# A change to a kernel

A Trainium2 kernel in raw Bass. Each change is traced through the code before it is run; then its result is given, and at the end why.

## The kernel

This version passes the check below. Parts that the changes do not touch are left out, as marked.

~~~python
from contextlib import ExitStack
import numpy as np
import concourse.bass as bass
from concourse import mybir
ALU=mybir.AluOpType; ACT=mybir.ActivationFunctionType; AX=mybir.AxisListType
F32=mybir.dt.float32; I32=mybir.dt.int32; U32=mybir.dt.uint32; BF16=mybir.dt.bfloat16
P=128; D=64; M=16384; NT=M//P; EPS=1e-5
HALVES=[(0,slice(0,D)),(1,slice(D,P))]
GI=16
AI=32
T=256; C=64; NC=T//C; LANES=2; ITERS=64//2//LANES
DECAY=-0.6065306597126334
PE_STEPS="xg h0 proj glin vtok zz ss BKt At gtk bon G1 G2 L p2 x2 p4 x4 p8 x8 EE MKV E2 Z0 Z1 W W1T Sp0 O0 U1 Sp1 O1 U2 Sp2 O2 U3 O3 yT wo".split()
# ... lines 14 to 23 stand in the diff
NE=262144; EC=NE//P
RC=EC
CW=64; NCH=RC//CW; NB=3; FPC=2
OOB=float(1<<20)
BIG=1e30
ROW=24
KBIAS=0x20000000
LOC=11; XL=7
class Lane:
    def __init__(self,banks,pe,act,dve,first):
        self.ps=banks; self.pe=pe; self.act=act; self.dve=dve; self.first=first
def merge_at(j,half):
    start=sum(14+i for i in range(1,j))
    return (start+1+(half*(1+j)))%2
def network():
    steps=[("x",1<<b,1<<lv if lv<LOC else 0) for lv in range(1,LOC+1) for b in range(lv-1,-1,-1)]
    for j in range(1,XL+1):
        steps+=[("sign",j,0),("move",2*j-1,0)]+[("x",16<<b,0) for b in range(j-1,-1,-1)]
# ... lines 42 to 48 stand in the diff
        sem=lambda n: ctx.enter_context(nc.semaphore(n))
        dram=lambda n,s,d=F32: nc.dram_tensor(n,s,d,kind="Internal").ap()
        xTd=dram("xT_d",(32*D,512)); tbl=dram("node_table",(M,ROW)); yd=dram("expert_out",(M,4*D))
        keys_d=dram("sorted_keys",(NE,)); sort_d=dram("sort_exchange",(NE,)); piv_d=dram("row_pivots",(P,RC//64)); first_d=dram("row_firsts",(P,))
        ep_d=dram("end_positions",(M+1,)); ad_e=dram("edge_dst_terms",(NE,4)); sums_d=dram("sums_sorted",(NE,ROW))
        H=sb("h_res",[P,NT,D]); ident=sb("ident",[P,P]); ones_f=sb("ones_f",[P,P])
        A0=0; C0=12164; D0=31620; TOTAL=42300; S0=TOTAL-2*RC
        arena=sb("arena",[P,TOTAL])
        def bump(off,end):
            at=[off]
            def take(shape,dt=F32):
                n=int(np.prod(shape)); n=n if dt!=BF16 else (n+1)//2
                v=arena[:,at[0]:at[0]+n]; at[0]+=n
                assert at[0]<=end,(at[0],end)
                if dt!=F32: v=v.bitcast(dt)
                if len(shape)==2: v=v.rearrange("p (a b) -> p a b",b=shape[1])
                if len(shape)==3: v=v.rearrange("p (a b c) -> p a b c",b=shape[1],c=shape[2])
                return v
            take.at=at
            return take
        PS=[pt(f"bank{k}",[P,512]) for k in range(8)]
        zero_b=sb("zero_b",[P,P],BF16); rowp_f=sb("rowp_f",[P,1]); rowp_i=sb("rowp_i",[P,1],I32); rowbase=sb("rowbase",[P,1])
        sgn_i=sb("sign_bits",[P,8],I32); sgn=sb("signs",[P,8]); sgm=sb("sign_changes",[P,8])
        thr=sb("node_thresholds",[P,NT],I32); frow=sb("row_firsts_all",[P,P]); piv=sb("pivots",[P,RC//64]); prevk=sb("previous_row_last",[P,1])
        r1=sb("search_a",[P,NT]); r2=sb("search_b",[P,NT]); r3=sb("search_c",[P,NT]); idx1=sb("pivot_row_idx",[P,NT],I32); idx2=sb("key_block_idx",[P,NT],I32)
        endp=sb("end_pos",[P,NT]); startp=sb("start_pos",[P,NT]); none_=sb("no_edges",[P,NT]); sidx=sb("start_idx",[P,NT],I32); eidx=sb("end_idx",[P,NT],I32)
        zrow=sb("zero_word",[1,1]); rowk=sb("row_flags",[P,8]); rowi=sb("row_ints",[P,8],I32); fidx=sb("first_end_idx",[P,1],I32); didx=sb("first_dst_idx",[P,1],I32)
# ... lines 76 to 82 stand in the diff
        s_sd=sem("sort_block_ready"); s_st=sem("sort_block_stored"); s_sl=sem("sort_block_loaded")
        s_ks=sem("keys_stored"); s_fr=sem("row_firsts_loaded"); s_i2=sem("search_indices_ready"); s_l2=sem("pivots_gathered"); s_l3=sem("blocks_gathered")
        s_eps=sem("end_positions_ready"); s_ep=sem("end_positions_stored"); s_epl=sem("start_positions_loaded"); s_zf=sem("zeros_for_terms_ready"); s_zs=sem("terms_zeroed")
        s_gi=sem("gather_indices_ready"); s_ads=sem("dst_terms_scattered"); s_adl=sem("dst_terms_loaded"); s_d0=sem("first_dst_gathered")
        s_gat=[sem(f"gathered_{k}") for k in range(NB)]; s_sum=sem("sums_ready"); s_sst=[sem(f"sums_stored_{k}") for k in range(NB)]
        s_xa=sem("exp_arguments_ready"); s_xd=sem("exp_done"); s_ct=sem("carry_ready"); s_cp=sem("carry_transposed"); s_ca=sem("carry_exp_arguments"); s_ce=sem("carry_exp_done")
        s_fg=sem("first_ends_gathered"); s_fw2=sem("first_ends_ready"); s_fs=sem("first_ends_scattered"); s_eg=[sem(f"ends_gathered_{g}") for g in range(NT//32)]
        s_na=sem("node_exp_arguments"); s_ne=sem("node_exp_done")
# ... lines 91 to 94 left out
        lora=front([2,P]); bg=front([D]); wo=front([2,D])
        cols=front([len(COLS)]); rows=front([5,D])
        onesblk=front([P])
        tab=front([2,2*D]); tm=front([2,D]); tst=front([4])
        embT=front([256])[0:D]; w1T=front([D])[0:D]; w2T=front([D])[0:D]; tb1=front([1])[0:D]; hT=front([256])[0:D]
# ... lines 100 to 103 left out
        s_tv=sem("table_variance")
        early=bump(front.at[0],S0); dst_i=early([EC],I32); src_i=early([EC],I32)
        L=[]
        for l in range(LANES):
            B=Lane(PS[4*l:4*l+4],sem(f"pe_step_{l}"),sem(f"act_step_{l}"),sem(f"dve_step_{l}"),1); L.append(B)
            B.ld=sem(f"tokens_loaded_{l}"); B.tk=front([512],I32)
# ... lines 110 to 119 left out
        s_w=sem("weights_loaded"); s_c=sem("masks_ready"); s_cb=sem("masks_copied"); s_prep=sem("weights_ready");
        s_t=sem("table_matmul"); s_ta=sem("table_act"); s_tt=sem("table_ready"); s_out=sem("out_stored"); s_z=sem("zeros_ready"); s_g=sem("pool_chain")
        col=lambda n: cols[:,COLS.index(n):COLS.index(n)+1]
        STEPS=dict(pe=PE_STEPS,act=ACT_STEPS,dve=DVE_STEPS)
        def mk(eng,me):
            def wait(l,i,*names):
                for e,st,sm in (("pe",PE_STEPS,L[l].pe),("act",ACT_STEPS,L[l].act),("dve",DVE_STEPS,L[l].dve)):
                    at=[st.index(nm.split(":")[1]) for nm in names if nm.split(":")[0]==e]
                    if at: eng.wait_ge(sm,i*len(st)+max(at)+(2 if e=="dve" else 1))
                if me=="pe": nc.tensor.ldweights(zero_b[:,:],tile_position=(0,0))
            return wait
        def c4(t): return t.rearrange("p (c t) -> p c t",c=4)
# ... lines 132 to 138 stand in the diff
        iot=sb("iota8",[P,8]); iot_i=sb("iota8_i",[P,8],I32); mk_i=sb("mask_iota",[P,2],I32); mkf=sb("mask_iota_f",[P,2])
        eps=sb("eps",[P,1])
        xn=bump(C0,D0)([NT,D])
        sq=bump(C0+8192,D0)([NT,D])
        lst=sb("ln_stat",[P,4,NT])
# ... lines 144 to 154 stand in the diff
            B.PT=take([4,P]); B.mx=take([8]); B.rs=take([8]); B.o=take([D]); B.oT=take([P])
        GL=lanes("gat",2,4,first=1); take=bump(C0+8192,D0)
        for B in GL:
            B.xs=take([4,D]); B.xT=take([512]); B.tm=take([4,16])
        YL=lanes("ffn1",2,4,first=1); take=bump(D0,D0+5130)
        for B in YL:
            B.xT=take([512]); B.hT=take([2,512]); B.ys=take([2,512])
        s_xst=[sem("xT_stored_0"),sem("xT_stored_1")]; s_tst=[sem("table_stored_0"),sem("table_stored_1")]
        s_xld=[sem("xT_loaded_0"),sem("xT_loaded_1")]; s_yst=[[sem(f"y{q}_stored_{l}") for l in range(2)] for q in range(2)]
        s_fw=sem("layer0_weights_loaded"); s_w2=sem("layer1_weights_loaded"); s_one=sem("ones_rows_ready")
        def need(eng,B,steps,i,*names,gate=False):
            for e,sm in (("pe",B.pe),("act",B.act),("dve",B.dve)):
                at=[steps[e].index(nm.split(":")[1]) for nm in names if nm.split(":")[0]==e]
                if at: eng.wait_ge(sm,i*len(steps[e])+max(at)+1+(B.first if e=="dve" else 0))
        def ended(eng,L,steps,iters):
            for B in L:
                for e,sm in (("pe",B.pe),("act",B.act),("dve",B.dve)):
                    eng.wait_ge(sm,iters*len(steps[e])+(B.first if e=="dve" else 0))
        def four(t): return t.rearrange("p (a b) -> p a b",a=4)
        fin=sb("final_rows",[P,3,16])
# ... lines 175 to 184 left out
        s_th=sem("gate_difference_ready"); s_tw=sem("gate_tanh_ready"); s_yl=[sem("y_loaded_0"),sem("y_loaded_1")]; s_yu=sem("y_used"); s_fn=sem("tokens_ready"); s_fv=sem("final_variance"); s_fl=sem("final_log"); s_fr2=sem("final_rstd")
        s_fin=sem("final_rows_loaded"); s_ya=sem("y_added")
# ... lines 187 to 192 left out
        def _(sp):
            sp.dma_start(dst_i, edges[1].rearrange("(p c) -> p c",p=P)).then_inc(s_ld,16)
            sp.dma_start(src_i, edges[0].rearrange("(p c) -> p c",p=P)).then_inc(s_ld,16)
            sp.dma_start(fin[:,:,:],fin_d).then_inc(s_fin,16)
# ... lines 197 to 211 left out
            with nc.allow_non_contiguous_dma(reason="one word per row"):
                sp.dma_start(first_d.unsqueeze(1),piv[:,0:1]).then_inc(s_ks,16)
            sp.dma_start(ep_d[0:1].unsqueeze(0),zrow[:,:]).then_inc(s_ep,16)
            sp.wait_ge(s_ks,48)
            sp.dma_start(frow[:,:],first_d.unsqueeze(0).broadcast_to((P,P))).then_inc(s_fr,16)
            with nc.allow_non_contiguous_dma(reason="one word per row"):
                sp.dma_start(prevk[1:P,:],keys2[0:P-1,RC-1:RC]).then_inc(s_fr,16)
# ... lines 219 to 227 stand in the diff
            with nc.allow_non_contiguous_dma(reason="node order"):
                sp.dma_start(ep_d[1:M+1].rearrange("(t q) -> q t",q=P),endp[:,:]).then_inc(s_ep,16)
                sp.wait_ge(s_ep,32)
                sp.dma_start(startp[:,:],ep_d[0:M].rearrange("(t q) -> q t",q=P)).then_inc(s_epl,16)
# ... lines 232 to 234 left out
            sp.dma_start(ad_e.rearrange("(p a b) f -> p a (b f)",p=P,a=16),zfill.unsqueeze(1).broadcast_to((P,16,512))).then_inc(s_zs,16)
            with sp.Fori(0,GI) as i:
                for l in range(2):
                    need(sp,GL[l],G_STEPS,i,"act:xTs")
                    sp.dma_start(x4[:,bass.ds(i*2+l,1),:],GL[l].xT[0:D].unsqueeze(1)).then_inc(s_xst[l],16)
                    need(sp,GL[l],G_STEPS,i,"dve:rd")
                    sp.dma_start(t4[:,bass.ds((i*2+l)*4,4),:],nodeG[:,bass.ds((i*2+l)*4,4),:]).then_inc(s_tst[l],16)
            ended(sp,GL,G_STEPS,GI)
            for l in range(2): sp.wait_ge(s_xst[l],16*GI); sp.wait_ge(s_tst[l],16*GI)
            def y_load(i):
                for l in range(2):
                    if i: need(sp,YL[l],Y_STEPS,i-1,"pe:h3")
                    sp.dma_start(YL[l].xT[0:D].unsqueeze(1),x4[:,i*2+l:i*2+l+1,:]).then_inc(s_xld[l],16)
            def y_store(i):
                for q in range(2):
                    for l in range(2):
                        need(sp,YL[l],Y_STEPS,i,f"dve:b{q}")
                        sp.dma_start(y4[:,(i*2+l)*4:(i*2+l)*4+4,q,:],four(YL[l].ys[:,q,:])).then_inc(s_yst[q][l],16)
            y_load(0)
            sp.wait_ge(s_ads,16*NT)
# ... lines 255 to 261 left out
            for q in range(2):
                for l in range(2): sp.wait_ge(s_yst[q][l],16*GI)
            yv=yd.rearrange("(n p) f -> p n f",p=P)
            def y_in(i,first):
                for b in range(2):
                    if not first: sp.wait_ge(s_yu,2*i+b-1)
                    sp.dma_start(yb[b],yv[:,bass.ds((i*2+b)*8,8),:]).then_inc(s_yl[b],16)
# ... lines 269 to 272 left out
            sp.dma_start(out.rearrange("(n p) f -> p n f",p=P), H[:,:,:]).then_inc(s_out,16)
            sp.wait_ge(s_out,16)
        @block.gpsimd
        def _(pool):
            G=nc.gpsimd; n=[0]
            def lk(ins):
                n[0]+=1; ins.then_inc(s_g,1); pool.wait_ge(s_g,n[0])
# ... lines 280 to 287 left out
            G.memset(ones_f[:,:],1.0).then_inc(s_mc,1)
            pool.wait_ge(s_mc,1)
            lk(G.memset(raw[:,:,:],0.0))
            lk(G.memset(graw[:,:,:],0.0)); lk(G.memset(wo[:,:,:],0.0)); G.memset(lora[:,:,:],0.0).then_inc(s_z,1)
# ... lines 292 to 307 left out
            G.memset(zfill,0.0).then_inc(s_zf,1)
            pool.wait_ge(s_i2,1)
            for t in range(NT):
                G.indirect_dma_start(out=land2[:,t,:],out_offset=None,in_=piv_d,in_offset=bass.IndirectOffsetOnAxis(ap=idx1[:,t:t+1],axis=0)).then_inc(s_l2,16)
            pool.wait_ge(s_i2,2)
            for t in range(NT):
                G.indirect_dma_start(out=land3[:,t,:],out_offset=None,in_=keysb,in_offset=bass.IndirectOffsetOnAxis(ap=idx2[:,t:t+1],axis=0)).then_inc(s_l3,16)
            pool.wait_ge(s_gi,1); pool.wait_ge(s_zs,16)
            for i in range(GI):
                for l in range(2):
                    need(pool,GL[l],G_STEPS,i,"dve:rd")
                    for t in range((i*2+l)*4,(i*2+l)*4+4):
                        G.indirect_dma_start(out=ad_e,out_offset=bass.IndirectOffsetOnAxis(ap=sidx[:,t:t+1],axis=0),
                            in_=nodeG[:,t,20:24],in_offset=None,bounds_check=NE-1,oob_is_err=False).then_inc(s_ads,16)
            ended(pool,GL,G_STEPS,GI)
            for l in range(2): pool.wait_ge(s_tst[l],16*GI)
            G.indirect_dma_start(out=dst0,out_offset=None,in_=tbl,in_offset=bass.IndirectOffsetOnAxis(ap=didx[:,0:1],axis=0)).then_inc(s_d0,16)
# ... lines 325 to 337 left out
        def _(pe):
            mm=lambda o,a,b,st=True,sp_=True: nc.tensor.matmul(o,a,b,start=st,stop=sp_,skip_group_check=True)
# ... lines 340 to 349 left out
            def it(i):
                def step(fn):
                    for l in range(LANES):
                        B=L[l]
                        r=fn(l,B,lambda *n: wait(l,i,*n))
                        r.then_inc(B.pe,1)
                def xg(l,B,w):
# ... lines 357 to 362 left out
                def h0(l,B,w):
# ... lines 364 to 368 left out
                def proj(l,B,w):
# ... lines 370 to 396 left out
                def each(o,a,b,l,B):
# ... lines 398 to 522 left out
                def wof(l,B,w):
                    w("act:yTs")
                    for t in range(2):
                        r=mm(B.ps[0][:,T+t*P:T+(t+1)*P],B.yT[:,t*P:(t+1)*P],wo[:,:,:].rearrange("p h d -> p (h d)"))
                    return r
                step(wof)
            idh=i64
# ... lines 530 to 567 stand in the diff
                    for B in AL:
                        need(pe,B,A_STEPS,i,*names)
                        fn(B).then_inc(B.pe,1)
                def xT(B):
                    pe.wait_ge(B.dve,i*len(A_STEPS["dve"])+1)
                    return mm(B.ps[0][0:D,0:P],B.xs,ident[:,:])
                step(xT,"act:xs")
                def qkv(B):
# ... lines 576 to 596 left out
            with pe.Fori(0,GI) as i:
                def step(fn,*names):
                    for B in GL:
                        need(pe,B,G_STEPS,i,*names)
                        fn(B).then_inc(B.pe,1)
                def xT(B):
                    for t in range(4): r=mm(B.ps[0][0:D,t*P:(t+1)*P],B.xs[:,t,:],ident[:,:])
                    return r
# ... lines 605 to 611 left out
                def h(e,B): return mm(B.ps[e%2][:,:],lw1[0:D,e,:],B.xT[0:D])
                def y(e,B):
                    for t in range(4): r=mm(four(B.ps[2+e//2][:,:])[:,t,(e%2)*D:(e%2+1)*D],B.hT[:,e%2,t*P:(t+1)*P],lw2[:,e,:])
                    return r
# ... lines 616 to 629 left out
            nc.tensor.transpose(PS[1][:,32:52],cM[0:20,0:P],ident[0:20,0:20]).then_inc(s_cp,1)
        @block.scalar
        def _(act):
            A=nc.scalar
            act.wait_ge(s_t,1)
            A.activation(hT[:,:],L[0].ps[0][0:D,0:256],ACT.Relu,bias=tb1[:,0:1]).then_inc(s_ta,1)
            for k in range(2):
# ... lines 637 to 639 left out
                A.activation(tst[:,0:2],tst[:,0:2],ACT.Exp,scale=-0.5).then_inc(s_ta,1)
# ... lines 641 to 643 left out
            for l in range(LANES): act.dma_start(L[l].tk[:,:],xr[l:l+1,:].broadcast_to((P,512))).then_inc(L[l].ld,16)
            def it(i):
                def step(fn,*need):
                    for l in range(LANES):
                        wait(l,i,*need)
                        fn(L[l]).then_inc(L[l].act,1)
                step(lambda B:A.copy(B.h0[:,:,:],B.ps[1][:,0:T].rearrange("p (c t) -> p c t",c=4)),"pe:h0")
                for l in range(LANES):
                    wait(l,i,"dve:oneh")
                    act.dma_start(L[l].tk[:,:],xr[bass.ds((i+1)*LANES+l,1),:].broadcast_to((P,512))).then_inc(L[l].ld,16)
# ... lines 654 to 690 left out
            def norm_act(k):
                for c in range(2):
                    h=slice(c*D,(c+1)*D)
                    nl[0]+=1; act.wait_ge(s_la,nl[0])
                    A.activation(sq[:,h,:],xn[:,h,:],ACT.Square).then_inc(s_lb,1)
                    nl[0]+=1; act.wait_ge(s_la,nl[0])
                    A.activation(lst[:,2,h],lst[:,1,h],ACT.Ln,scale=1.0/D,bias=eps[:,0:1]).then_inc(s_lc,1)
# ... lines 698 to 715 stand in the diff
                def step(fn,*names):
                    for l,B in enumerate(AL):
                        need(act,B,A_STEPS,i,*names)
                        fn(B,l).then_inc(B.act,1)
                def xs(B,l):
                    return A.copy(B.xs.unsqueeze(1),xn[:,bass.ds(i*4+l,1),:])
                step(xs)
# ... lines 723 to 731 left out
            def gat(i,first):
                def step(fn,*names):
                    for l,B in enumerate(GL):
                        need(act,B,G_STEPS,i,*names)
                        fn(B,l).then_inc(B.act,1)
                step(lambda B,l:A.copy(B.xs,xn[:,bass.ds((i*2+l)*4,4),:]))
                def xTs(B,l):
# ... lines 739 to 748 left out
            for j in range(NCH):
                for i in range(FPC*j,min(FPC*j+FPC,GI)):
                    for u in range(4):
                        for B in YL:
                            need(act,B,Y_STEPS,i,f"pe:h{u}")
                            A.activation(B.hT[:,u%2,:],B.ps[u%2][:,:],ACT.Gelu,bias=lb1[:,u:u+1]).then_inc(B.act,1)
# ... lines 755 to 760 left out
            for g in range(NG):
# ... lines 762 to 765 left out
                A.activation(F.st[:,2,:],F.st[:,1,:],ACT.Ln,scale=1.0/16,bias=eps[:,0:1]).then_inc(s_fl,1)
                act.wait_ge(s_fl,g+1)
                A.activation(F.st[:,3,:],F.st[:,2,:],ACT.Exp,scale=-0.5).then_inc(s_fr2,1)
                act.wait_ge(s_th,g+1)
                A.activation(F.dd,F.dd,ACT.Tanh,scale=0.5).then_inc(s_tw,1)
        @block.vector
        def _(dve):
            V=nc.vector; n=[0]
            def lk(ins):
                n[0]+=1; ins.then_inc(s_v,1); dve.wait_ge(s_v,n[0])
# ... lines 776 to 816 left out
            h0=tab[:,:,D:2*D]; xl=tab[:,:,0:D]
            lk(V.tensor_tensor(h0,L[0].ps[1][:,0:2*D].rearrange("p (v d) -> p v d",v=2),bc(0),ALU.add))
            def norm(dst,k):
                lk(V.tensor_reduce(tst[:,2:4],h0,AX.X,ALU.add))
                lk(V.tensor_scalar(tst[:,2:4],tst[:,2:4],1.0/D,None,ALU.mult))
                lk(V.tensor_tensor(dst,h0,tst[:,2:4].unsqueeze(2).broadcast_to((P,2,D)),ALU.subtract))
                lk(V.tensor_tensor(tm[:,:,:],dst,dst,ALU.mult))
                lk(V.tensor_reduce(tst[:,2:4],tm[:,:,:],AX.X,ALU.add))
                V.tensor_scalar(tst[:,2:4],tst[:,2:4],1.0/D,EPS,ALU.mult,ALU.add).then_inc(s_tv,1)
                dve.wait_ge(s_ta,3+2*k)
                lk(V.tensor_tensor(dst,dst,tst[:,0:2].unsqueeze(2).broadcast_to((P,2,D)),ALU.mult))
# ... lines 828 to 839 left out
            def exchange(d,up):
# ... lines 841 to 845 left out
                else:
                    x,y=(t.rearrange("p (g u b w d) -> p g u b w d",u=2,b=up//(2*d),w=2,d=d) for t in (x,y))
                    for u in range(2):
                        V.tensor_tensor(y[:,:,u,:,0,:],x[:,:,u,:,0,:],x[:,:,u,:,1,:],ALU.max if u else ALU.min)
                        last=V.tensor_tensor(y[:,:,u,:,1,:],x[:,:,u,:,0,:],x[:,:,u,:,1,:],ALU.min if u else ALU.max)
# ... lines 851 to 888 left out
            def it(i):
                def step(fn,*need):
                    for l in range(LANES):
                        wait(l,i,*need)
                        fn(L[l],l).then_inc(L[l].dve,1)
# ... lines 894 to 940 left out
                step(lambda B,l:V.tensor_tensor(H[:,bass.ds((i*LANES+l)*4,4),:].rearrange("p (h t) d -> p h t d",t=2),B.ps[0][:,T:2*T].rearrange("p (t h d) -> p h t d",t=2,h=2),B.h0[:,:,:].rearrange("p (h t) d -> p h t d",t=2),ALU.add),"pe:wo","act:h0s")
            for i in range(ITERS): it(i)
            while at[0]<SORT: sort_step()
            for l in range(LANES):
                dve.wait_ge(L[l].ld,16*(ITERS+1))
                dve.wait_ge(L[l].pe,ITERS*len(PE_STEPS)); dve.wait_ge(L[l].act,ITERS*len(ACT_STEPS)); dve.wait_ge(L[l].dve,ITERS*len(DVE_STEPS)+1)
            lk(V.memset(eps[:,:],EPS))
# ... lines 948 to 954 stand in the diff
                    V.scalar_tensor_tensor(out=dst[:,h,:],in0=row(0),scalar=-1.0/D,in1=src[:,h,:],op0=ALU.mult,op1=ALU.add).then_inc(s_la,1)
# ... lines 956 to 1012 stand in the diff
            lk(V.tensor_scalar(mk_i[:,0:1],mk_i[:,0:1],6,None,ALU.logical_shift_right))
            lk(V.tensor_copy(mkf[:,:],mk_i[:,:]))
            V.tensor_scalar(hmask,iot[:,:],mkf[:,1:2],None,ALU.is_equal)
            V.tensor_scalar(vmask,iot[:,0:2],mkf[:,0:1],None,ALU.is_equal)
            for B in AL:
                V.memset(B.xT[D:D+1],1.0); V.memset(B.oT[D:D+1],1.0)
# ... lines 1019 to 1023 left out
            def prepare(i):
                ki=K[0].bitcast(I32); kd=K[1].bitcast(I32)
                if i==13:
                    dve.wait_ge(s_l2,16*NT)
# ... lines 1028 to 1032 left out
                if i==24:
                    dve.wait_ge(s_l3,16*NT)
# ... lines 1035 to 1068 left out
            for i in range(AI):
                prepare(i)
                def step(fn,*names):
                    for l,B in enumerate(AL):
                        need(dve,B,A_STEPS,i,*names)
                        fn(B,l).then_inc(B.dve,1)
# ... lines 1075 to 1084 left out
                def hh(B,l):
                    v=H[:,bass.ds(i*4+l,1),:]
                    return V.tensor_tensor(v,v,B.ps[0][:,448:512].unsqueeze(1),ALU.add)
# ... lines 1088 to 1091 left out
            with dve.Fori(0,GI) as i:
                def step(fn,*names):
                    for l,B in enumerate(GL):
                        need(dve,B,G_STEPS,i,*names)
                        if not names[1:]: dve.wait_ge(B.dve,i*len(G_STEPS["dve"])+1)
                        fn(B,l).then_inc(B.dve,1)
# ... lines 1098 to 1106 left out
            def bias1(i):
                for q in range(2):
                    for l,B in enumerate(YL):
# ... lines 1110 to 1112 left out
                        V.tensor_tensor(v(B.ys[:,q,:]),v(B.ps[2+q][:,:]),b4(lb2[:,2*q:2*q+2,:].rearrange("p a b -> p (a b)")),ALU.add).then_inc(B.dve,1)
            head=lambda f: f//4 if f<16 else f-16
            for j in range(NCH):
# ... lines 1116 to 1120 left out
                for f in range(4):
                    last=V.tensor_tensor_scan(adx[:,cs,f],cont[:,cs],adx[:,cs,f],0.0 if j==0 else adx[:,c0-1,f:f+1],ALU.mult,ALU.add)
# ... lines 1123 to 1127 left out
                for f in range(4):
                    last=V.tensor_tensor_scan(mm_[:,1:CW+1,f],neg[:,cs],ee[:,:,f],carry[:,1-b,20+f:21+f],ALU.add,ALU.max)
# ... lines 1130 to 1132 left out
                V.tensor_tensor(xe[:,0],xe[:,0],mm_[:,1:CW+1,:],ALU.subtract).then_inc(s_xa,1)
# ... lines 1134 to 1138 left out
                for f in range(20):
                    last=V.tensor_tensor_scan(R[:,:,f],xe[:,0,:,head(f)],R[:,:,f],carry[:,1-b,f:f+1],ALU.mult,ALU.add)
# ... lines 1141 to 1147 left out
            V.tensor_copy(rowx[:,2,:],rowk[:,6:7].broadcast_to((P,20))).then_inc(s_ct,1)
# ... lines 1149 to 1155 left out
            V.tensor_tensor(cT[0:20,3,:],cT[0:20,3,:],cM[0:20,1:P+1],ALU.subtract).then_inc(s_ca,1)
            dve.wait_ge(s_ce,1)
            lk(V.tensor_tensor(cT[0:20,4,:],cT[0:20,4,:],cT[0:20,0,:],ALU.mult))
            V.tensor_tensor_scan(cS[0:20,1:P+1],cT[0:20,3,:],cT[0:20,4,:],0.0,ALU.mult,ALU.add).then_inc(s_ct,1)
# ... lines 1160 to 1165 left out
            V.tensor_tensor(fixw[:,1,:],crow[:,1,16:20],fixw[:,1,:],ALU.subtract).then_inc(s_ca,1)
            dve.wait_ge(s_ce,2)
            f4=lambda t: t.rearrange("p (g e) -> p g e",e=4); w4=lambda k: fixw[:,k,:].unsqueeze(2).broadcast_to((P,4,4))
            for k,t in ((0,fixr),(1,crow[:,0,:])):
                V.tensor_tensor(f4(t[:,0:16]),f4(t[:,0:16]),w4(k),ALU.mult)
                last=V.tensor_tensor(t[:,16:20],t[:,16:20],fixw[:,k,:],ALU.mult)
            lk(last)
            V.tensor_tensor(fixr[:,0:20],fixr[:,0:20],crow[:,0,:],ALU.add).then_inc(s_fw2,1)
            dve.wait_ge(s_fin,16)
            for g in range(NG):
# ... lines 1176 to 1185 left out
                V.tensor_tensor(F.nx[:,1],esf[:,ts,:],F.den,ALU.subtract).then_inc(s_na,1)
# ... lines 1187 to 1199 left out
                V.tensor_reduce(F.st[:,1,:],F.asq,AX.X,ALU.add).then_inc(s_fv,1)
# ... lines 1201 to 1211 left out
                V.tensor_tensor(F.dd,F.m8[:,:,0],F.m8[:,:,1],ALU.subtract).then_inc(s_th,1)
# ... lines 1213 to 1221 left out
                for u in range(GT//8):
                    k=g*(GT//8)+u; b=k%2
                    dve.wait_ge(s_yl[b],16*(k//2)+16)
                    V.tensor_tensor(ey(yt),ey(yb[b]),F.wf4[:,u*8:u*8+8,:].unsqueeze(3).broadcast_to((P,8,4,D)),ALU.mult).then_inc(s_yu,1)
                    dve.wait_ge(s_yu,k+1)
                    lk(V.tensor_tensor(yt[:,:,0:2*D],yt[:,:,0:2*D],yt[:,:,2*D:4*D],ALU.add))
                    lk(V.tensor_tensor(yt[:,:,0:D],yt[:,:,0:D],yt[:,:,D:2*D],ALU.add))
# ... lines 1229 to 1235 stand in the diff
    from concourse import mybir as _mybir
    from concourse.bass_utils import run_bass_kernel_spmd as _run
    a={k:_np.asarray(v) for k,v in q.items()}
    two=lambda w: _np.concatenate([w,w],0)
    c=lambda w: w.reshape(-1,1)
    rep=lambda v: _np.broadcast_to(v,(128,)+v.shape)
    aug=lambda w,b: _np.concatenate([w,b[None]],0)
    part=lambda p: {n[len(p):]:v for n,v in a.items() if n.startswith(p)}
    tok,g,f,t,m=part('L0_tok_'),part('L0_attn_'),part('L0_ffn_'),part('L1_attn_'),part('L1_ffn_')
    ins=dict(x=_np.concatenate([a['x'],_np.zeros((4,256),a['x'].dtype)]),embT=tok['emb_table'].T,w1T=tok['W1'][:,:64].T,tb1=c(tok['b1']),w2T=tok['W2'].T,
        rows=rep(_np.stack([tok['b2'],tok['gamma'],tok['beta'],g['gn_w'],g['gn_b']])),
# ... lines 1247 to 1253 stand in the diff
    nc = _bacc.Bacc("TRN2", target_bir_lowering=False, num_devices=1)
    arrays, args = {}, []
    for name in _NAMES:
        v = _np.ascontiguousarray(ins[name])
        arrays[f"in_{name}_dram"] = v
        args.append(nc.dram_tensor(f"in_{name}_dram", v.shape, _mybir.dt.from_np(v.dtype), kind="ExternalInput").ap())
    args.append(nc.dram_tensor("out_dram", (16384, 64), _mybir.dt.float32, kind="ExternalOutput").ap())
# ... lines 1261 to 1263 left out
~~~

## The check

Each version is built for the chip and then run in the instruction-level simulator with its race detector on. The run must end, and the outputs must be finite and agree with the reference within bounds. A version can fail by a data race, a semaphore race, a deadlock, NaN or inf, wrong values, a read of memory that it has not written, or a refusal by the build. The simulator fills memory that was never written with NaN and refuses most reads of bytes that still belong to an earlier tile. The race detector takes semaphore waits and drains, with what follows from them, as order. Queue order serves between TensorE's matmuls and transposes, except in the row-tile case below; on another engine it does not order a compute instruction's write after an earlier compute instruction's read, whatever the distance. It also counts as data races, when nothing orders them, two engines on one PSUM bank and 32-partition quadrant, reads included; two matmuls from different row tiles of one tiling mode into one bank and quadrant; and two Pool instructions in which different Q7 cores both read or both write the same 16 partitions, the cores being counted from each operand's start partition. A wait on an engine's compute instruction covers its earlier compute instructions. Most reads of SBUF or PSUM bytes last written under another tensor's name are refused, padding included.

## Change 1, to the kernel above

~~~diff
--- before.py
+++ after.py
@@ -14,10 +14,6 @@
 ACT_STEPS="h0s xs V th za sgt tw ta sq e1 e2 e3 lnk rn BKs Ats gts bons p2s p4s p8s EEs MKVs E2s Z0s W1Ts S1 S2 S3 Os osq lnv rstd yTs".split()
 DVE_STEPS="oneh sg w cs cm a kq ssm kn A R b0 B t1 kp K rk g1 g2 l o d1 d2 d4 d8 Z1 W U1 U2 U3 mu oc var on gw gb bv ob og h".split()
 COLS="b_w b_a k_k k_a r_k mr mw mk mv ma mg b_w2 b_a2 nk_a".split()
-F_STEPS=dict(
-    pe=["xT","lg","h0","h1"]+[s for e in range(8) for s in ([f"y{e}",f"h{e+2}"] if e<6 else [f"y{e}"])]+["wT","bias"],
-    act=["xTs","lgs","th"]+[f"g{e}" for e in range(8)]+["wTs"],
-    dve="xg xb mx mi mf dd w1 w2 q0 q1 q0w q1w wf".split()+[f"{s}{p}" for p in range(4) for s in ("ym","ya","yb")]+["ab","h"])
 A_STEPS=dict(pe="xT qkv sc PT pv oT pj".split(), act="xs xTs q ex PTs oTs".split(), dve="kb vb mx sb sm rc on h".split())
 G_STEPS=dict(pe="xT hg".split(), act="xs xTs hgs".split(), dve="ms rs md rd".split())
 Y_STEPS=dict(pe=["h0","h1","y0","h2","y1","h3","y2","y3"], act=[f"g{e}" for e in range(4)], dve=["b0","b1"])
@@ -42,7 +38,7 @@
         steps+=[("move",2*j,0)]+[("x",1<<b,0) for b in range(LOC-1,-1,-1)]
     return steps
 def prog(nc, x, embT_d, w1T_d, tb1_d, w2T_d, rows_d, proj_d, wv_d, ag_d, lora_d, bg_d, wo_d, cols_d,
-         gam_d, wr_d, w1_d, b1_d, w2_d, b2_d, qkv_d, proj1_d, wg_d, att_d, lw1_d, lb1_d, lw2_d, lb2_d, fin_d, edges, out):
+         gam_d, wr_d, br_d, w1_d, b1_d, w2_d, b2_d, qkv_d, proj1_d, wg_d, att_d, lw1_d, lb1_d, lw2_d, lb2_d, fin_d, edges, out):
     with ExitStack() as ctx:
         sb=lambda n,s,d=F32: ctx.enter_context(nc.sbuf_tensor(n,s,d))
         pt=lambda n,s,d=F32: ctx.enter_context(nc.psum_tensor(n,s,d))
@@ -76,7 +72,7 @@
         sorting=bump(S0,TOTAL); K=[sorting([RC]),sorting([RC])]
         late=bump(A0,C0); gidx=late([RC],I32); cont=late([RC]); neg=late([RC]); nodeG=late([NT,ROW]); zfill=late([512]); esf=late([NT,4])
         rowx=late([3,20]); crow=late([2,20]); fixr=late([ROW]); fixw=late([2,4]); dst0=late([ROW]); cT=late([5,P]); cM=late([P+1]); cS=late([P+1])
-        land2=bump(A0,C0)([NT,32]); land3=bump(A0,C0)([NT,64]); same=bump(3*RC,C0)([RC])
+        land2=bump(D0,TOTAL)([NT,32]); land3=bump(A0,C0)([NT,64]); same=bump(3*RC,C0)([RC])
         strm=bump(C0,D0); adx=strm([RC,4]); rch=strm([NB*CW,ROW]).rearrange("p (s c) f -> p s c f",s=NB)
         ee=strm([CW,4]); mm_=strm([CW+1,4]); xe=strm([2*CW,4]).rearrange("p (k c) f -> p k c f",k=2); carry=strm([2,ROW])
         s_ld=sem("edges_loaded"); s_const=sem("constants_ready"); s_v=sem("dve_step"); s_key=sem("keys_ready")
@@ -132,7 +128,7 @@
         halves=HALVES
         s_mc=sem("layer_masks_ready")
         con=bump(D0+4400,S0)
-        fgam=con([2,D]); fwr=con([8]); fw1=con([8,P]); fb1=con([8]); fw2=con([8,D]); fb2=con([D])
+        fgam=con([2]); fwr=con([8]); fbr=con([8]); fw1=con([8,P]); fb1=con([8]); fw2=con([8,D]); fb2=con([D]); i2=con([D])
         con2=bump(D0+5130,S0)
         aw=con2([3*D]); ap=con2([D]); hmask=con2([8]); vmask=con2([2])
         gw=con2([16]); gatt=con2([2,16]); lw1=con2([4,P]); lb1=con2([4]); lw2=con2([4,D]); lb2=con2([4,D])
@@ -144,11 +140,19 @@
         s_la=sem("norm_to_act"); s_lb=sem("norm_from_act"); s_lc=sem("norm_log")
         def lanes(pref,n,banks,first=0):
             return [Lane(PS[l*banks:(l+1)*banks],sem(f"{pref}_pe_{l}"),sem(f"{pref}_act_{l}"),sem(f"{pref}_dve_{l}"),first) for l in range(n)]
-        FL=lanes("ffn0",2,4); take=bump(C0+8192,D0)
-        for B in FL:
-            B.xs=take([4,D]); B.xT=take([512]); B.hT=take([2,512]); B.lg=take([4,8]); B.mx=take([4,8])
-            B.mi=take([4,8],U32); B.mf=take([4,2]); B.dm=take([1]); B.dd=take([4]); B.w12=take([4,2])
-            B.q=take([2,32]); B.wf=take([4,8]); B.tmp=take([4,2,D]); B.acc=take([4,D]); B.wTs=take([512])
+        big=bump(A0,C0); xTa=big([NT//2,P]); sel=big([8,P])
+        take=bump(C0+8192,D0)
+        GC=NT//2; lgs=take([GC,8]); t8=take([GC,8]); q0=take([GC,8]); q1=take([GC,8]); lg2=take([GC,8])
+        m1=take([GC]); m2=take([GC]); i1=take([GC]); dd0=take([GC]); w12=take([2,GC]); iom=take([8]); pm_i=take([1],I32); pm=take([1])
+        wfa=take([NT+4,8]); gT=take([8,512])
+        FL=[]
+        for l in range(2):
+            B=Lane(PS[4*l:4*l+4],None,None,None,0); FL.append(B)
+            B.hT=big([2,512]); B.hS=take([2,512]); B.oT=take([512])
+            B.h,B.g,B.y,B.bk=(sem(f"ffn0_{n}_{l}") for n in ("hidden","gates_spread","summed","turned_back"))
+            B.ge,B.ev,B.mu,B.ha=(sem(f"ffn0_{n}_{l}") for n in ("gelu","sum_copied","gated","added"))
+        s_xn=sem("ffn0_norm_half"); s_xt=sem("ffn0_turned"); s_xs=sem("ffn0_turned_copied"); s_lg=sem("ffn0_logits"); s_gd=sem("ffn0_gate_difference"); s_gt=sem("ffn0_gate_tanh")
+        s_gw=sem("ffn0_gates"); s_wt=sem("ffn0_gates_turned"); s_ws=sem("ffn0_gates_copied"); s_fc=sem("ffn0_constants"); NK=NT//8
         AL=lanes("attn1",4,2,first=1); take=bump(C0+8192,D0)
         for B in AL:
             B.xs=take([D]); B.xT=take([P]); B.Q=take([P]); B.K=take([8,D]); B.V=take([2,D]); B.E=take([8,D])
@@ -219,9 +223,9 @@
             for l in range(LANES):
                 sp.wait_ge(L[l].ld,16*(ITERS+1))
                 sp.wait_ge(L[l].dve,ITERS*len(DVE_STEPS)+1); sp.wait_ge(L[l].pe,ITERS*len(PE_STEPS)); sp.wait_ge(L[l].act,ITERS*len(ACT_STEPS))
-            for dst,src in [(fgam[:,:,:],gam_d),(fwr[0:D+1],wr_d),(fw1[0:D],w1_d),(fb1[:,:],b1_d),(fw2[:,:,:],w2_d),(fb2[0:8],b2_d)]:
+            for dst,src in [(fgam,gam_d),(fwr,wr_d),(fbr,br_d),(fw1,w1_d),(fb1,b1_d),(fw2,w2_d)]+[(fb2[32*k:32*k+8],b2_d) for k in range(4)]:
                 sp.dma_start(dst,src).then_inc(s_fw,16)
-            ended(sp,FL,F_STEPS,GI)
+            for B in FL: sp.wait_ge(B.ha,NK); sp.wait_ge(B.y,8*NK)
             for dst,src in [(aw[0:D+1],qkv_d),(ap[0:D+1],proj1_d),(gw[0:D],wg_d),(gatt,att_d),(lw1[0:D],lw1_d),(lb1,lb1_d),(lw2,lw2_d),(lb2,lb2_d)]:
                 sp.dma_start(dst,src).then_inc(s_w2,16)
             sp.wait_ge(s_eps,1)
@@ -530,38 +534,63 @@
             with pe.Fori(0,ITERS) as i:
                 it(i)
             for l in range(LANES): pe.wait_ge(L[l].dve,ITERS*len(DVE_STEPS)+1)
-            pe.wait_ge(s_mc,1); pe.wait_ge(s_fw,16*6)
-            pe.wait_ge(s_one,1)
-            with pe.Fori(0,GI) as i:
-                def step(fn,*names):
-                    for B in FL:
-                        need(pe,B,F_STEPS,i,*names)
-                        fn(B).then_inc(B.pe,1)
-                def xT(B):
-                    for t in range(4): r=mm(B.ps[3][0:D,t*P:(t+1)*P],B.xs[:,t,:],ident[:,:])
-                    return r
-                step(xT,"dve:xb")
-                def lg(B):
-                    for t in range(4): r=mm(B.ps[3][:,t*8:(t+1)*8],B.xT[0:D+1,t*P:(t+1)*P],fwr[0:D+1])
-                    return r
-                step(lg,"act:xTs")
-                h=lambda e: (lambda B: mm(B.ps[e%2][:,:],fw1[0:D,e,:],B.xT[0:D]))
-                step(h(0)); step(h(1))
-                for e in range(8):
-                    def y(B):
-                        for t in range(4): r=mm(four(B.ps[2][:,:])[:,t,(e%2)*D:(e%2+1)*D],B.hT[:,e%2,t*P:(t+1)*P],fw2[:,e,:])
-                        return r
-                    step(y,f"act:g{e}",*([f"dve:ym{e//2-1}"] if e>=2 and e%2==0 else []))
-                    if e<6: step(h(e+2))
-                def wT(B):
-                    for t in range(4): r=mm(B.ps[3][0:8,t*P:(t+1)*P],B.wf[:,t,:],ident[:,:])
-                    return r
-                step(wT,"dve:wf")
-                def bias(B):
-                    for t in range(4): r=mm(B.ps[3][:,t*D:(t+1)*D],B.wTs[0:8,t*P:(t+1)*P],fb2[0:8])
-                    return r
-                step(bias,"act:wTs")
-            ended(pe,FL,F_STEPS,GI)
+            pe.wait_ge(s_mc,1); pe.wait_ge(s_fw,16*10); pe.wait_ge(s_fc,1)
+            def turned(g):
+                pe.wait_ge(s_xn,g//8+1)
+                if g>=2: pe.wait_ge(s_xs,g-1)
+                for u in range(4): r=nc.tensor.transpose(PS[g%2][:,u*P:(u+1)*P],xn[:,8*g+2*u:8*g+2*u+2,:].rearrange("p a d -> p (a d)"),ident[:,:])
+                r.then_inc(s_xt,1)
+            def logits(g):
+                pe.wait_ge(s_xs,g+1)
+                for u in range(4):
+                    for l,s in HALVES: r=mm(PS[(2,6)[g//8]+l][:,(4*(g%8)+u)*8:(4*(g%8)+u+1)*8],xTa[s,4*g+u,:],fwr[s,:])
+                r.then_inc(s_lg,1)
+            turned(0)
+            for g in range(1,NK+1):
+                if g<NK: turned(g)
+                logits(g-1)
+            for b in range(8):
+                pe.wait_ge(s_gw,b//4+1)
+                if b>=4: pe.wait_ge(s_ws,b-3)
+                for k in range(4):
+                    for u in range(4):
+                        t=8*(2*b+k//2)+2*u+k%2
+                        r=mm(PS[(4,5,0,1)[b%4]][32*k:32*k+32,u*P:(u+1)*P],wfa[:,t:t+4,:].rearrange("p a b -> p (a b)"),ident[:,:])
+                r.then_inc(s_wt,1)
+            pe.wait_ge(s_ws,8); pe.wait_ge(s_xs,NK)
+            LAST=8*NK
+            def hidden(l,n):
+                B=FL[l]; s=HALVES[l][1]
+                if n>=2: pe.wait_ge(B.ge,n-1)
+                mm(B.ps[n%2][:,:],fw1[s,n%8,:],xTa[s,4*(n//8):4*(n//8)+4,:].rearrange("p u t -> p (u t)")).then_inc(B.h,1)
+            def spread(l,n):
+                B=FL[l]; k=n//8; s=32*((k%2)*2+l)
+                if n: pe.wait_ge(B.mu,n)
+                mm(B.ps[2][:,:],sel[s:s+8,n%8,:],gT[s:s+8,k//2,:]).then_inc(B.g,1)
+            def summed(l,n):
+                B=FL[l]; e=n%8; k=n//8; s=32*((k%2)*2+l); o=HALVES[e%2][1]
+                pe.wait_ge(B.mu,n+1)
+                if e==0:
+                    if k: pe.wait_ge(B.ha,k)
+                    mm(B.ps[3][0:D,:],fb2[s:s+8,:],gT[s:s+8,k//2,:],True,False)
+                mm(B.ps[3][o,:],fw2[:,e,:],B.hS[:,n%2,:],e==1,e>=6).then_inc(B.y,1)
+            def back(l,k):
+                B=FL[l]
+                pe.wait_ge(B.ev,k+1)
+                for u in range(4): r=mm(B.ps[3][:,u*D:(u+1)*D],B.oT[:,u*P:(u+1)*P],i2)
+                r.then_inc(B.bk,1)
+            for n in range(2):
+                for l in range(2): hidden(l,n)
+            for l in range(2): spread(l,0)
+            for n in range(LAST):
+                for l in range(2):
+                    if n%8==0 and n: back(l,n//8-1)
+                    summed(l,n)
+                    if n+1<LAST: spread(l,n+1)
+                for l in range(2):
+                    if n+2<LAST: hidden(l,n+2)
+            for l in range(2): back(l,NK-1)
+            for B in FL: pe.wait_ge(B.ha,NK); pe.wait_ge(B.ge,LAST); pe.wait_ge(B.mu,LAST)
             pe.wait_ge(s_w2,16*8)
             with pe.Fori(0,AI) as i:
                 def step(fn,*names):
@@ -698,18 +727,28 @@
                     act.wait_ge(s_lc,nl[0]//2)
                     A.activation(lst[:,3,h],lst[:,2,h],ACT.Exp,scale=-0.5).then_inc(s_lb,1)
             norm_act(0); norm_act(1)
-            with act.Fori(0,GI) as i:
-                def step(fn,*names):
+            act.wait_ge(s_fw,16*10)
+            for g in range(NK):
+                act.wait_ge(s_xt,g+1)
+                A.activation(xTa[:,4*g:4*g+4,:].rearrange("p u t -> p (u t)"),PS[g%2][:,:],ACT.Identity,scale=fgam[:,0:1],bias=fgam[:,1:2]).then_inc(s_xs,1)
+            for c in range(2):
+                act.wait_ge(s_gd,c+1)
+                A.activation(dd0,dd0,ACT.Tanh,scale=0.5).then_inc(s_gt,1)
+                for b in range(4*c,4*c+4):
+                    act.wait_ge(s_wt,b+1)
+                    A.copy(gT[:,b,:],PS[(4,5,0,1)[b%4]][:,:]).then_inc(s_ws,1)
+            for n in range(8*NK):
+                for B in FL:
+                    act.wait_ge(B.h,n+1)
+                    if n>=2: act.wait_ge(B.mu,n-1)
+                    A.activation(B.hT[:,n%2,:],B.ps[n%2][:,:],ACT.Gelu,bias=fb1[:,n%8:n%8+1]).then_inc(B.ge,1)
+                if n%8==0 and n or n==8*NK-1:
+                    k=n//8-1 if n<8*NK-1 else NK-1
                     for B in FL:
-                        need(act,B,F_STEPS,i,*names)
-                        fn(B).then_inc(B.act,1)
-                step(lambda B:A.copy(B.xT[0:D],B.ps[3][0:D,:]),"pe:xT")
-                step(lambda B:A.copy(B.lg.rearrange("p a b -> p (a b)"),B.ps[3][:,0:32]),"pe:lg")
-                step(lambda B:A.activation(B.dd,B.dd,ACT.Tanh,scale=0.5),"dve:dd")
-                for e in range(8):
-                    step(lambda B:A.activation(B.hT[:,e%2,:],B.ps[e%2][:,:],ACT.Gelu,bias=fb1[:,e:e+1]),f"pe:h{e}")
-                step(lambda B:A.copy(B.wTs[0:8],B.ps[3][0:8,:]),"pe:wT")
-            ended(act,FL,F_STEPS,GI)
+                        act.wait_ge(B.y,8*k+8)
+                        if k: act.wait_ge(B.bk,k)
+                        A.copy(B.oT,B.ps[3][:,:]).then_inc(B.ev,1)
+            for B in FL: act.wait_ge(B.ha,NK)
             norm_act(2)
             s_=slice
             with act.Fori(0,AI) as i:
@@ -948,7 +987,7 @@
             dve.wait_ge(s_mc,1)
             lk(V.tensor_copy(iot[:,:],iot_i[:,:]))
             nl=[0]; nb=[0]
-            def norm(src,dst):
+            def norm(src,dst,each=None):
                 for c in range(2):
                     h=slice(c*D,(c+1)*D); row=lambda k: lst[:,k,h].unsqueeze(2).broadcast_to((P,D,D))
                     lk(V.tensor_reduce(lst[:,0,h],src[:,h,:],AX.X,ALU.add))
@@ -956,57 +995,53 @@
                     nl[0]+=1; nb[0]+=1; dve.wait_ge(s_la,nl[0]); dve.wait_ge(s_lb,nb[0])
                     V.tensor_reduce(lst[:,1,h],sq[:,h,:],AX.X,ALU.add).then_inc(s_la,1)
                     nl[0]+=1; nb[0]+=1; dve.wait_ge(s_lb,nb[0])
-                    lk(V.tensor_tensor(dst[:,h,:],dst[:,h,:],row(3),ALU.mult))
+                    last=V.tensor_tensor(dst[:,h,:],dst[:,h,:],row(3),ALU.mult)
+                    if each is None: lk(last)
+                    else: last.then_inc(each,1); dve.wait_ge(each,c+1)
             norm(H[:,:,:],xn)
-            norm(xn,xn)
-            for B in FL:
-                V.memset(B.mf[:,:,:],0.0)
-                last=V.memset(B.xT[D:D+1],1.0)
-            last.then_inc(s_one,1)
-            dve.wait_ge(s_one,1)
-            dve.wait_ge(s_fw,16*6)
             b4=lambda t: t.unsqueeze(1).broadcast_to((P,4)+tuple(t.shape[1:]))
-            with dve.Fori(0,GI) as i:
-                def step(fn,*names):
-                    for l,B in enumerate(FL):
-                        need(dve,B,F_STEPS,i,*names)
-                        fn(B,l).then_inc(B.dve,1)
-                step(lambda B,l:V.tensor_tensor(B.xs,xn[:,bass.ds((i*2+l)*4,4),:],b4(fgam[:,0,:]),ALU.mult))
-                step(lambda B,l:V.tensor_tensor(B.xs,B.xs,b4(fgam[:,1,:]),ALU.add),"dve:xg")
-                def mx(B,l):
-                    V.tensor_copy(B.dm[:,0:1],B.mf[:,0,0:1])
-                    for t in range(4): r=V.max(B.mx[:,t,:],B.lg[:,t,:])
-                    return r
-                step(mx,"act:lgs")
-                def mi(B,l):
-                    V.tensor_copy(B.dm[:,0:1],B.mx[:,0,0:1])
-                    for t in range(4): r=V.max_index(B.mi[:,t,:],B.mx[:,t,:],B.lg[:,t,:])
-                    return r
-                step(mi,"dve:mx")
-                step(lambda B,l:V.tensor_copy(B.mf,B.mi[:,:,0:2]),"dve:mi")
-                step(lambda B,l:V.tensor_tensor(B.dd,B.mx[:,:,0],B.mx[:,:,1],ALU.subtract))
-                step(lambda B,l:V.tensor_scalar(B.w12[:,:,0],B.dd,0.5,0.5,ALU.mult,ALU.add),"act:th")
-                step(lambda B,l:V.tensor_scalar(B.w12[:,:,1],B.dd,-0.5,0.5,ALU.mult,ALU.add))
-                i8=iot[:,:].unsqueeze(1).broadcast_to((P,4,8)); q8=lambda B,k: B.q[:,k,:].rearrange("p (a b) -> p a b",a=4)
-                e8=lambda t: t.unsqueeze(2).broadcast_to((P,4,8))
-                for k in range(2):
-                    step(lambda B,l:V.tensor_tensor(q8(B,k),i8,e8(B.mf[:,:,k]),ALU.is_equal),"dve:mf")
-                for k in range(2):
-                    step(lambda B,l:V.tensor_tensor(q8(B,k),q8(B,k),e8(B.w12[:,:,k]),ALU.mult),"dve:q1","dve:w2")
-                step(lambda B,l:V.tensor_tensor(B.wf,q8(B,0),q8(B,1),ALU.add),"dve:q1w")
-                for p in range(4):
-                    step(lambda B,l:V.tensor_tensor(B.tmp,B.ps[2][:,:].rearrange("p (t e d) -> p t e d",t=4,e=2),B.wf[:,:,2*p:2*p+2].unsqueeze(3).broadcast_to((P,4,2,D)),ALU.mult),f"pe:y{2*p+1}",*(["dve:wf"] if p==0 else [f"dve:yb{p-1}"]))
-                    if p==0:
-                        step(lambda B,l:V.tensor_copy(B.acc,B.tmp[:,:,0,:]),f"dve:ym{p}")
-                    else:
-                        step(lambda B,l:V.tensor_tensor(B.acc,B.acc,B.tmp[:,:,0,:],ALU.add),f"dve:ym{p}")
-                    step(lambda B,l:V.tensor_tensor(B.acc,B.acc,B.tmp[:,:,1,:],ALU.add),f"dve:ya{p}")
-                step(lambda B,l:V.tensor_tensor(B.acc,B.acc,four(B.ps[3][:,0:256]),ALU.add),"pe:bias","dve:yb3")
-                def hh(B,l):
-                    v=H[:,bass.ds((i*2+l)*4,4),:]
-                    return V.tensor_tensor(v,v,B.acc,ALU.add)
-                step(hh,"dve:ab")
-            ended(dve,FL,F_STEPS,GI)
+            V.tensor_scalar(iom,iot[:,:],-8.0,None,ALU.add)
+            V.memset(wfa[:,NT:NT+4,:],0.0)
+            V.tensor_copy(i2[0:D],ident[0:D,0:D]); V.tensor_copy(i2[D:P],ident[D:P,D:P])
+            lk(V.tensor_scalar(pm_i,rowp_i[:,:],31,None,ALU.bitwise_and))
+            lk(V.tensor_copy(pm,pm_i))
+            lk(V.tensor_scalar(t8[:,0,:],iot[:,:],pm[:,0:1],None,ALU.is_equal))
+            V.tensor_copy(sel,t8[:,0,:].unsqueeze(2).broadcast_to((P,8,P))).then_inc(s_fc,1)
+            dve.wait_ge(s_fc,1)
+            norm(xn,xn,s_xn)
+            dve.wait_ge(s_fw,16*10)
+            g8=lambda t: t.unsqueeze(2).broadcast_to((P,GC,8)); r8=lambda t: t.unsqueeze(1).broadcast_to((P,GC,8))
+            for c in range(2):
+                dve.wait_ge(s_lg,8*c+8)
+                for l in range(2): last=V.tensor_tensor(lgs.rearrange("p (v l) e -> p v l e",l=2)[:,:,l,:],PS[(2,6)[c]+l][:,0:256].rearrange("p (t e) -> p t e",e=8),fbr.unsqueeze(1).broadcast_to((P,GC//2,8)),ALU.add)
+                lk(last)
+                for lv,m,q in ((lgs,m1,q0),(lg2,m2,q1)):
+                    lk(V.tensor_reduce(m,lv,AX.X,ALU.max))
+                    lk(V.tensor_tensor(t8,lv,g8(m),ALU.is_equal))
+                    lk(V.tensor_tensor(t8,t8,r8(iom),ALU.mult))
+                    lk(V.tensor_reduce(i1,t8,AX.X,ALU.min))
+                    lk(V.tensor_tensor(q,r8(iom),g8(i1),ALU.is_equal))
+                    if q is q0: lk(V.scalar_tensor_tensor(out=lg2,in0=q,scalar=-BIG,in1=lgs,op0=ALU.mult,op1=ALU.add))
+                V.tensor_tensor(dd0,m1,m2,ALU.subtract).then_inc(s_gd,1)
+                dve.wait_ge(s_gt,c+1)
+                V.tensor_scalar(w12[:,0,:],dd0,0.5,0.5,ALU.mult,ALU.add)
+                lk(V.tensor_scalar(w12[:,1,:],dd0,-0.5,0.5,ALU.mult,ALU.add))
+                V.tensor_tensor(q0,q0,g8(w12[:,0,:]),ALU.mult)
+                lk(V.tensor_tensor(q1,q1,g8(w12[:,1,:]),ALU.mult))
+                V.tensor_tensor(wfa[:,c*GC:(c+1)*GC,:],q0,q1,ALU.add).then_inc(s_gw,1)
+                dve.wait_ge(s_gw,c+1)
+            for x in range(8*NK+1):
+                for l,B in enumerate(FL):
+                    if x%8==1 and x>1 or x==8*NK:
+                        k=x//8-1
+                        dve.wait_ge(B.bk,k+1)
+                        v=H[:,8*k:8*k+8,:].rearrange("p (u a) d -> p u a d",a=2)[:,:,l,:]
+                        V.tensor_tensor(v,v,B.ps[3][:,0:256].rearrange("p (u d) -> p u d",u=4),ALU.add).then_inc(B.ha,1)
+                    if x<8*NK:
+                        dve.wait_ge(B.ge,x+1); dve.wait_ge(B.g,x+1)
+                        if x>=2: dve.wait_ge(B.y,x-1)
+                        V.tensor_tensor(B.hS[:,x%2,:],B.hT[:,x%2,:],B.ps[2][:,:],ALU.mult).then_inc(B.mu,1)
+            for B in FL: dve.wait_ge(B.ha,NK); dve.wait_ge(B.y,8*NK); dve.wait_ge(B.bk,NK); dve.wait_ge(B.ge,8*NK); dve.wait_ge(B.ev,NK)
             norm(H[:,:,:],xn)
             V.memset(eps[:,:],EPS)
             lk(V.tensor_scalar(mk_i[:,1:2],mk_i[:,0:1],63,3,ALU.bitwise_and,ALU.logical_shift_right))
@@ -1229,7 +1264,7 @@
                     v=H[:,k*8:k*8+8,:]
                     lk(V.tensor_tensor(v,v,yt[:,:,0:D],ALU.add))
             V.tensor_copy(rowbase[:,:],rowp_f[:,:]).then_inc(s_fn,1)
-_NAMES="x embT w1T tb1 w2T rows proj wv ag lora bg wo cols gam wr w1 b1 w2 b2 qkv proj1 wg att lw1 lb1 lw2 lb2 fin edges".split()
+_NAMES="x embT w1T tb1 w2T rows proj wv ag lora bg wo cols gam wr br w1 b1 w2 b2 qkv proj1 wg att lw1 lb1 lw2 lb2 fin edges".split()
 def kernel(**q):
     import numpy as _np
     import concourse.bacc as _bacc
@@ -1247,7 +1282,7 @@
         proj=_np.stack([g['W_r'],g['W_k'],g['A_w'],g['A_a']],1),wv=two(g['W_v']),ag=g['A_g'],
         lora=_np.stack([g['B_w'],g['B_a']],1),bg=g['B_g'],wo=g['W_o'],
         cols=_np.concatenate([two(c(g[n])) for n in ('b_w','b_a','k_k','k_a','r_k')]+[two(c(g['x_mix'][j])) for j in (0,1,2,3,4,5)],1),
-        gam=rep(_np.stack([f['gamma'],f['beta']])),wr=aug(f['Wr'],f['br']),w1=f['W1'].transpose(1,0,2),b1=f['b1'].T,w2=f['W2'].transpose(1,0,2),b2=f['b2'],
+        gam=two(_np.stack([f['gamma'],f['beta']],1)),wr=two(f['Wr']),br=rep(f['br']),w1=two(f['W1'].transpose(1,0,2)),b1=f['b1'].T,w2=f['W2'].transpose(1,0,2),b2=f['b2'],
         qkv=aug(t['qkv_w'],t['qkv_b']),proj1=aug(t['proj_w'],t['proj_b']),wg=m['W_gat'],att=rep(_np.stack([m['att_src'].reshape(16),m['att_dst'].reshape(16)])),
         lw1=m['W1'].transpose(1,0,2),lb1=m['b1'].T,lw2=m['W2'].transpose(1,0,2),lb2=rep(m['b2']),
         fin=rep(_np.stack([m['b_gat'],m['ln_gamma'],m['ln_beta']])),edges=m['edge_index'])
~~~

### Trace

1. Hunks in order.
   - F_STEPS is deleted, and `prog` and `_NAMES` gain `br_d`/`br`.
   - `land2` moves from A0 to D0.
   - Constants: `fgam` becomes [2]; `fbr` and `i2` are new.
   - FL is rebuilt. `big` at A0 holds xTa, sel and hT. `take` at C0+8192 holds lgs, t8, q0, q1, lg2, m1, m2, i1, dd0, w12, iom, pm_i, pm, wfa, gT, hS and oT. New semaphores come with it.
   - SP issues ten weight DMAs and has new end waits.
   - PE gets turned/logits/gate turns/hidden/spread/summed/back.
   - ACT gets the matching loops.
   - DVE: `norm` gains `each`; then constants, top-2 and the gating loop.
   - Host: gam, wr, br and w1 are repacked.

2. Space. RC=2048, so S0=42300-4096=38204. `con` starts at 36020 and takes 2+8+8+1024+8+512+64+64=1690, ending at 37710, which fits. `big` takes 8192+1024+2·1024=11264, below C0=12164. `land2` is 128·32=4096 words, 31620 to 35716, below `con` (36020) and `con2` (36750).

3. Offsets of `take`, starting at 12164+8192=20356. lgs, t8, q0, q1 and lg2 are 512 each, ending at 22916. m1, m2, i1 and dd0 are 64 each, ending at 23172. w12 ends at 23300, iom is 23300..23308, pm_i is 23308 and pm is 23309. wfa (132·8=1056) runs 23310..24366, gT (4096) ends at 28462, and two lanes of 1536 end at 31534, below 31620. It fits.

4. Weights. Six destinations plus four fb2 slices less the old one: fgam, fwr, fbr, fw1, fb1, fw2 and 4 of fb2 make ten. `s_fw,16*10` agrees on PE, ACT and DVE. The layouts from `two(...)` give 128 rows for fwr and fw1, as `fwr[s,:]` and `fw1[s,...]` need.

5. PSUM in the front part. turned(g) writes bank g%2. At g=2 it waits `s_xs>=1`, the ACT copy of g=0. logits(0..7) writes banks 2 and 3, and logits(8..15) banks 6 and 7. Rows 0-63 always go to the lower bank and rows 64-127 to the upper, so two row tiles never share a bank. DVE reads 2/3 after `s_lg>=8` while PE writes 6/7. Gate turns use banks 4,5,0,1. Bank 0 at b=2 was last read by ACT for g=14, and logits(15) already waited for `s_xs>=16`. For b=4, `s_ws>=1` frees bank 4. No conflict.

6. Does the gate turn read unwritten memory? b=3, k=3, u=3 gives t=8·7+6+1=63 and reads wfa tiles 63..66, though only 0..63 are written after `s_gw` 1. Those words, 23822..23846, lie inside `sq` (20356..28548) of the same arena, which ACT's Square has filled. The values are finite and go only to unused rows 32k+8 and up. The later DVE write at c=1 follows `s_gt>=2`, which ACT issues after `s_wt>=4`, so it is ordered. No refusal arises here.

7. That overlap raises a larger question: which take buffers are filled before `sq` is written again? DVE order is `norm(H,xn)`, then `V.tensor_scalar(iom,iot[:,:],-8.0,None,ALU.add)`, the wfa tail memset, i2, pm_i, pm, `t8[:,0,:]`, sel, and only then `norm(xn,xn,s_xn)`. In that second norm ACT runs `A.activation(sq[:,h,:],xn[:,h,:],ACT.Square)`. The unchanged line `sq=bump(C0+8192,D0)([NT,D])` still places sq at 20356. iom sits 2944 words in, exactly tile 46, columns 0..7, which belongs to h=0:64. So iom is overwritten by eight squares per partition. sel is in `big` and i2 in `con`, so both survive; pm and t8 are finished with. iom is used later and never rewritten.

8. Is this a race rather than plain corruption? The iom write precedes several `lk` waits and `dve.wait_ge(s_fc,1)`. ACT's Square waits for a later `s_la`, incremented by DVE after that. The write is ordered after, so the detector has nothing to report. DVE's reads of iom follow `s_lb`, also ordered.

9. Effect, c=0, first pair. `t8=(lgs==m1)` holds one 1. Multiplied by iom=xn², which is non-negative, it gives one non-negative entry and seven zeros. `i1=min` is therefore 0. `q=(iom==0)` is zero unless a centred value is exactly 0. q0 is all zero, lg2 equals lgs, q1 is zero as well and m2=m1. w12 is 0.5 each, but q0·w and q1·w are zero, so wfa=0 and gT=0. With the intended iom=-8..-1 the minimum would have picked the first maximum. Everything stays finite.

10. Main loop, sync. x=0: gelu, spread, mul, summed(0) with the bias in rows 0-63 `start=True`, then e=0 accumulates; e=1 starts rows 64-127, separate quadrants. At n=8, ACT copies after `y>=8`, back waits `ev>=1`, and summed(0,8) waits `mu>=9` and `ha>=1`. DVE at x=9 lane 0 needs only `bk>=1` before adding ha, then `g>=10` from spread(0,9), which is issued after summed(0,8). Lane 1 follows in the same way. Last: ACT n=127 waits `y>=128`, PE's final back waits `ev>=16`, and DVE x=128 waits `bk>=16`. No cycle.

11. Row tiles in the loop. Spread goes from partition 0 to 64 as k goes 0 to 1 in ps[2]; `B.mu` orders these. The bias matmul alternates likewise in ps[3], ordered by `B.ha`. The mapping t=8k+2u+l agrees with H's `[:,:,l,:]`. This part is sound but multiplies by zero gates.

12. s_one loses its increment. The visible PE and DVE waits on it go too. The AL memsets' closing lines are left out and cannot be judged.

13. Weighing. The certain fault is iom clobbered by sq before the top-2 uses it. The layer-0 expert output, biases included, becomes zero for nearly all tokens, and H lacks a whole block that later layers build on. No race, hang or NaN is found ahead of it. The forecast is finite, wrong output.

Verdict before the run: it gives wrong values (chance of passing: 4 in 100).

### Result

The version failed with a data race.

~~~text
RaceCondition: Single-core race (core 0)
WRITE(arena) without proper synchronization with prior op WRITE(arena) which is Pool instruction #31, but this WRITE is only synchronized with Pool instructions through #30.
Prior Instruction I-599 :  PL Memset wait:S[act_step_1]>=544 out=[dt.float32@arena_set+9216:[[42300, 128], [1, 512]]] mode=Const constant=0  update:S[zeros_for_terms_ready]++1
Current Instruction I-11957 : ACT Activation wait:S[ffn0_hidden_0]>=1 out=[dt.float32@arena_set+9216:[[42300, 128], [1, 512]]] in=[dt.float32@bank0_set:[[512, 128], [1, 512]], dt.float32@arena_set+37062:[[42300, 128], [1, 1]], 1, 0] func=ActivationFunctionType.Gelu  update:S[ffn0_gelu_0]++1
~~~

## Trying a fix

The prior write is Pool's `G.memset(zfill,0.0)`; the current one is ACT's first Gelu. Both cover arena words 9216 to 9727. `late` puts zfill after 3·2048+128·24=9216 words; the change's `big` puts lane 0's hT after 8192+1024=9216. The memset waits only for the token layer, and nothing makes ACT wait for it. Ordering ACT behind it would still let Gelu overwrite the zeros that SP later copies to `ad_e`. The memset must follow the last use of hT. `B.ha` reaching NK follows every gating read of hT, so Pool can wait there. The same kind of overlap hits `iom` and the wfa tail: the second norm's `sq` overwrites both (trace step 7 for iom), so both writes must follow that norm.

~~~diff
--- before.py
+++ after.py
@@ -310,4 +310,5 @@
             for l in range(LANES): pool.wait_ge(L[l].ld,16*(ITERS+1))
             for l in range(LANES): pool.wait_ge(L[l].dve,ITERS*len(DVE_STEPS)+1); pool.wait_ge(L[l].pe,ITERS*len(PE_STEPS)); pool.wait_ge(L[l].act,ITERS*len(ACT_STEPS))
+            for B in FL: pool.wait_ge(B.ha,NK)
             G.memset(zfill,0.0).then_inc(s_zf,1)
             pool.wait_ge(s_i2,1)
@@ -1001,6 +1002,4 @@
             norm(H[:,:,:],xn)
             b4=lambda t: t.unsqueeze(1).broadcast_to((P,4)+tuple(t.shape[1:]))
-            V.tensor_scalar(iom,iot[:,:],-8.0,None,ALU.add)
-            V.memset(wfa[:,NT:NT+4,:],0.0)
             V.tensor_copy(i2[0:D],ident[0:D,0:D]); V.tensor_copy(i2[D:P],ident[D:P,D:P])
             lk(V.tensor_scalar(pm_i,rowp_i[:,:],31,None,ALU.bitwise_and))
@@ -1010,4 +1009,6 @@
             dve.wait_ge(s_fc,1)
             norm(xn,xn,s_xn)
+            V.memset(wfa[:,NT:NT+4,:],0.0)
+            lk(V.tensor_scalar(iom,iot[:,:],-8.0,None,ALU.add))
             dve.wait_ge(s_fw,16*10)
             g8=lambda t: t.unsqueeze(2).broadcast_to((P,GC,8)); r8=lambda t: t.unsqueeze(1).broadcast_to((P,GC,8))
~~~

Each lane's `ha` reaches exactly 16, after DVE's last read of hT, so the memset is ordered and its zeros survive until SP reads them. SP's fill stands after its own FFN waits, so no cycle is visible. The moved DVE writes follow the norm's Square and reduce through `s_la` and `s_lb`, and precede the top-2. No space is added. The remaining risk is another overlap of `big` with a left-out early write, or a fault in the new loops. Chance of passing: 77 in 100.

The patched version passed the check.

The run bears out both overlaps as mended; the patched version was not run on a chip. The two waits cure the race and keep SP's zeros; lane 0's alone covers `zfill`, since lane 1's `hT` begins at word 10240. The increments of `s_i2` stand on left-out lines, so how early the gathers behind the memset could otherwise run cannot be read here. By the printed views, words from 11294, where `late` ends, up to C0 were another place for `zfill`. The `iom` and wfa hunks were not run alone; the tail reaches only unused rows, so moving it was not needed.

## Why change 1 failed

The rule, from the message and the stated check, is that two engines' writes to the same bytes must be ordered by semaphore waits or drains, whatever the names of the views. A wait in either direction quiets the detector, but only one that puts the memset after the last read of `hT` leaves both values whole. The code shows that a chip is harmed too; not run there.

In the kernel before the change the ffn0 lanes stood at C0+8192, so `zfill` had no such neighbour.

The second fault has its own rule: a constant that shares bytes with another view must be written after the last read of what that view held there, and nothing may write those bytes again before the constant's last read. Its order was clean, so no race would have named it; by the code its result is wrong values.

The trace in hindsight. Step 2 stopped short: "`big` takes 8192+1024+2·1024=11264, below C0=12164" is true, but it shows only that `big` fits, and the step went on as if nothing else at A0 were written during ffn0. The printed `late=bump(A0,C0)` line lists `zfill` there. Steps 10 and 11 followed the loop's semaphores but never asked who else writes `hT`'s bytes, so step 13's "No race, hang or NaN is found ahead of it" was wrong about the race, and its forecast of an output missed that the run stops at it.

Steps 7 to 9 hold by the code: `iom` at 23300 lies in `sq` and is overwritten by the second norm. This is a real second fault, not run on its own, because the race ended the run first. The patched version does not have it: `norm(xn,xn,s_xn)` now precedes the `iom` write.

Step 4's count of ten is right, but "less the old one" is muddled: the old six less `fb2`, plus `fbr`, make six, and the four `fb2` slices make ten.

To carry over. When a change places new buffers on a shared arena base, list every other view carved from that base with its word range and with its first write and last read on every engine; fitting under the end limit says nothing about overlap.
